# A change to a kernel

A Trainium2 kernel in raw Bass. Each change is traced through the code before it is run; then its result is given, and at the end why.

## The inputs

The reference program's inputs, by name, type and shape:

~~~text
x: float32 [4096, 256]
adj: float32 [4096, 4096]
L0_gnn_W: float32 [256, 256]
L1_gnn_weight: float32 [256, 256]
L1_gnn_bias: float32 [256]
L2_gnn_W: float32 [256, 256]
L2_gnn_b: float32 [256]
L3_gnn_W1: float32 [512, 256]
L3_gnn_W2: float32 [512, 256]
~~~

## The kernel

This version passes the check below. Parts that the changes do not touch are left out, as marked.

~~~python
from contextlib import ExitStack
import concourse.bass as bass
import numpy as np
from concourse import mybir
N = 4096
F = 256
P = 128
NB = N // P
GB = 4
NG = NB // GB
NC = NB // GB
GR = GB * P
FB = F // P
MW = 2 * F + 2
LO = F + 2
LN_EPS = 1e-5
ADJ_EPS = 1e-8
NORM_EPS = 1e-8
TINY = 1.2e-38
ADJ_SCALE = 256.0
W_SCALE = 64.0
P_SCALE = 4096.0
GN_SCALE = 64.0
LEAD = 3
PRE = -1
ATT = 2
SMALL_N = {PRE: F, 1: F, 2: F, 3: 2 * F, 4: 2 * F}
def build(nc, x, adj_t, w0, wg, bias_g, w2, bias_2, w3a, w3b, out):
    f32, f16 = mybir.dt.float32, mybir.dt.float16
    ALU, ACT = mybir.AluOpType, mybir.ActivationFunctionType
    ctx = ExitStack()
    with ctx:
        def sb(name, shape, dt):
            return ctx.enter_context(nc.sbuf_tensor(name, shape, dt))
        def pb(name, shape, dt):
            return ctx.enter_context(nc.psum_tensor(name, shape, dt))
        def sem(name):
            return ctx.enter_context(nc.semaphore(name))
        xres = sb("xres", [P, NB, F], f32)
        mov = [sb(f"mov{i}", [P, NB, MW], f16) for i in range(2)]
        shared = sb("shared", [P, 2 * FB * N // 2], f32)
        gnT = shared[:, :].bitcast(f16).rearrange("p (q n) -> p q n", q=2 * FB)
# ... lines 43 to 45 left out
        wraw = [shared[:, wofs[i]:wofs[i + 1]].rearrange("p (f n) -> p f n", f=FB) for i in range(5)]
# ... lines 47 to 50 left out
        adj = sb("adj", [P, 2, GB, GR], f32)
        ahi = sb("ahi", [P, 2, GB, GR], f16)
        alo = sb("alo", [P, 2, GB, GR], f16)
        expo = sb("expo", [P, GB, GR], f32)
        ev = sb("ev", [P, GB, F + 1], f32)
        o = sb("o", [P, GB, F], f32)
        hsp = sb("hsp", [P, 2, GB, F], f16)
        o2 = expo[:, 0:2, :].rearrange("p a n -> p (a n)").rearrange("p (b n) -> p b n", b=GB)
        hsp2 = expo[:, 2:4, :].rearrange("p a n -> p (a n)").bitcast(f16)\
            .rearrange("p (s b n) -> p s b n", s=2, b=GB)
        own = sb("own", [P, GB, F], f32)
        hT = sb("hT", [P, 2 * FB, GR], f16)
        bg = sb("bg", [P, F], f32)
        b2 = sb("b2", [P, F], f32)
        ident = sb("ident", [P, P], f16)
        diag = sb("diag", [P, NB], f32)
        d = sb("d", [P, NB], f32)
        dinv = sb("dinv", [P, NB], f32)
        dinv_w = sb("dinv_w", [P, NB], f32)
        neghalf = sb("neghalf", [P, NB], f32)
        stats = sb("stats", [P, GB, 6], f32)
# ... lines 72 to 86 left out
        psS = pb("psS", [P, 2, GR], f32)
        w0_loaded = sem("w0_loaded")
        w_loaded = sem("w_loaded")
        b_loaded = sem("b_loaded")
        diag_loaded = sem("diag_loaded")
        x_loaded = [sem(f"x_loaded{q}") for q in range(NG)]
        adj_loaded = [sem(f"adj_loaded{s}") for s in range(2)]
        stored = sem("stored")
        const_ready = sem("const_ready")
        ident_zero = sem("ident_zero")
        ones_ready = sem("ones_ready")
# ... lines 98 to 101 left out
        split_hi = sem("split_hi")
        split_ready = sem("split_ready")
        chunk_done = sem("chunk_done")
        sim_ready = sem("sim_ready")
        exp_ready = sem("exp_ready")
        num_ready = sem("num_ready")
        num_hi = sem("num_hi")
        num_split = sem("num_split")
        block_done = sem("block_done")
        acc_ready = sem("acc_ready")
# ... lines 112 to 142 left out
        gnT_ready = sem("gnT_ready")
        ALL = [0, 1, 2, 3, 4, 5]
        NORM = [PRE, 1, 2, 3]
        SMALL = [PRE, 1, 2, 3, 4]
        SELF = [0, 1]
        RES = [1, 2, 3, 5]
        SCALED = [1, 2, 3]
        DIRECT = [3, 4]
        MOVE = [PRE, 0, 1, 2, 3, 4]
        def at(passes, p, g, per=1, k=1):
            return (g + NG * passes.index(p)) * per + k
        PLAIN = [0, 1, 3, 4, 5]
        def chunk_no(p, g, c):
            return (g + NG * PLAIN.index(p)) * NC + c
        def all_chunk_no(p, g, c):
            return (g + NG * p) * NC + c
        def work(p, g):
            return (o2, hsp2, 1) if p == PRE and g % 2 else (o, hsp, 0)
        def small_bank(p, b):
            if SMALL_N[p] == 2 * F:
                return psW[:, :] if b % 2 == 0 else psS[:, 0, :]
            bank = psS[:, 1, :] if p == PRE and b >= 2 else psW
            return bank[:, (b % 2) * F:(b % 2 + 1) * F]
        block = ctx.enter_context(nc.Block())
        @block.sync
        def _(sp):
            def load(p, g, c, first=False):
                if not first:
                    q, h, e = (p, g, c - 2) if c >= 2 else ((p, g - 1, c + 6) if not isinstance(g, int) or g > 0
                                                            else (p - 1, NG - 1, c + 6))
                    if q == ATT:
                        sp.wait_ge(num_ready, h * NB + GB * (e + 1))
                    else:
                        sp.wait_ge(split_ready, chunk_no(q, h, e) + 1)
                row = (g * NC + c) * P if isinstance(g, int) else g * (NC * P) + c * P
                sp.dma_start(adj[:, c % 2, :, :].rearrange("p b n -> p (b n)"), adj_t[bass.ds(row, P), :])\
                    .then_inc(adj_loaded[c % 2], 16)
            def store(g):
                sp.wait_ge(x_ready, at(RES, 5, g))
                sp.dma_start(out[bass.ds(g * GR, GR), :].rearrange("(b p) n -> p b n", p=P),
                             xres[:, bass.ds(g * GB, GB), :]).then_inc(stored, 16)
            def group(p, g, first=False):
                for c in range(NC):
                    load(p, g, c, first and c < 2)
                    if p == 5 and c == 5 and not isinstance(g, int):
                        store(g - 1)
            sp.wait_ge(x_loaded[1], 16)
            for p in range(6):
                group(p, 0, first=p == 0)
                with sp.Fori(1, NG) as g:
                    group(p, g)
            store(NG - 1)
            sp.wait_ge(stored, 16 * NG)
        @block.gpsimd
        def _(pool):
            nc.gpsimd.memset(ident[:, :], 0.0).then_inc(ident_zero, 1)
            nc.gpsimd.memset(neghalf[:, :], -0.5).then_inc(const_ready, 1)
            pool.wait_ge(ident_zero, 1)
            nc.gpsimd.affine_select(out=ident[:, :], in_=ident[:, :], compare_op=ALU.not_equal, fill=1.0,
                                    base=0, pattern=[[-1, P]], channel_multiplier=1).then_inc(const_ready, 1)
            pool.wait_ge(const_ready, 2)
            def rstd_of(p, g, u=0):
                pool.wait_ge(var_ready, at(NORM, p, g))
                nc.gpsimd.tensor_tensor(out=rstd[:, u, :], in0=vare[:, u, :], in1=neghalf[:, 0:GB], op=ALU.pow)\
                    .then_inc(rstd_ready, 1)
            def tail(p, g):
                if p in SELF:
                    pool.wait_ge(mov_ready, at(MOVE, p - 1, g, GB, GB))
                    if not (isinstance(g, int) and p == 0):
                        pool.wait_ge(sum_ready, at(SELF, p, g, 1, 0))
                    rows = mov[p % 2][:, bass.ds(g * GB, GB), :]
                    nc.gpsimd.tensor_tensor(out=own[:, :, :], in0=rows[:, :, 0:F], in1=rows[:, :, LO:MW], op=ALU.add)\
                        .then_inc(own_ready, 1)
                if p == 0:
                    pool.wait_ge(row_ready, at([0], p, g, 2, 2))
                    nc.gpsimd.tensor_tensor(out=rowp[:, :], in0=rowc[:, :], in1=neghalf[:, 0:GB], op=ALU.pow)\
                        .then_inc(rowp_ready, 1)
                if p in NORM:
                    rstd_of(p, g)
                if p == 1:
                    for r in range(2):
                        pool.wait_ge(ssqc_ready, at([1], p, g, 2, r + 1))
                        nc.gpsimd.tensor_tensor(out=rnorm[:, 2 * r:2 * r + 2], in0=ssqc[:, 2 * r:2 * r + 2],
                                                in1=neghalf[:, 0:2], op=ALU.pow).then_inc(rnorm_ready, 1)
            with pool.Fori(0, NG, 2) as g:
                rstd_of(PRE, g, 0)
                rstd_of(PRE, g + 1, 1)
            pool.wait_ge(diag_one, 1)
            nc.gpsimd.tensor_tensor(out=d[:, :], in0=diag[:, :], in1=neghalf[:, :], op=ALU.pow).then_inc(d_ready, 1)
            for p in [0, 1, 2, 3]:
                if p == 0:
                    tail(0, 0)
                    with pool.Fori(1, NG) as g:
                        tail(p, g)
                else:
                    with pool.Fori(0, NG) as g:
                        tail(p, g)
        @block.tensor
        def _(pe):
# ... lines 242 to 250 left out
            def bank_free(p, g, b):
                if isinstance(g, int) and g == 0:
                    if p > 0:
                        pe.wait_ge(ev_ready, at(ALL, p - 1, NG - 1, GB, b + 1))
                else:
                    pe.wait_ge(ev_ready, at(ALL, p, g - 1, GB, b + 1))
# ... lines 257 to 270 left out
            def transposes(r, hsp):
                for q in range(2 * FB):
                    for b in range(2):
                        last = nc.tensor.transpose(psT[:, q, b * P:(b + 1) * P],
                                                   hsp[:, q // FB, 2 * r + b, (q % FB) * P:(q % FB + 1) * P],
                                                   ident[:, :])
                return last
            def small(p, g, r):
# ... lines 279 to 295 left out
                for b in range(2):
                    rows = slice((2 * r + b) * P, (2 * r + b + 1) * P)
                    to = small_bank(p, 2 * r + b)
                    for f in range(FB):
                        nc.tensor.matmul(to, hT[:, f, rows], whi[:, f, :], start=f == 0, stop=False)
                        nc.tensor.matmul(to, hT[:, f, rows], wlo[:, f, :], start=False, stop=False)
                        last = nc.tensor.matmul(to, hT[:, FB + f, rows], whi[:, f, :], start=False,
                                                stop=f == FB - 1)
                last.then_inc(small_ready, 1)
            def turn_gn(p, g, r):
                pe.wait_ge(gn_ready, at([1], p, g, GB, 2 * r + 2))
                if r == 0:
                    pe.wait_ge(hT_ready, at(SMALL, p, g, 2, 2))
                else:
                    pe.wait_ge(gnT_ready, at([1], p, g, 2, 1))
                transposes(r, hsp).then_inc(gn_turned, 1)
            def step(name, p, g):
                if name == "T0":
                    turn(p, g, 0)
                elif name == "W0T1":
                    small(p, g, 0)
                    turn(p, g, 1)
                elif name == "W1":
                    small(p, g, 1)
                elif p == 1:
                    turn_gn(p, g, int(name[1]))
            PLACES = {(3, 2): "T0", (4, 0): "W0T1", (5, 0): "W1", (6, 0): "G0", (6, 2): "G1"}
            ATT_PLACES = {10: "T0", 12: "W0T1", 15: "W1", 18: "G0", 20: "G1"}
            def moving_there(p, g, c):
                if isinstance(g, int) and g == 0:
                    pe.wait_ge(mov_ready, at(MOVE, p - 1, c, GB, 4))
            def group(p, g, tp, tg):
                for c in range(NC):
                    pe.wait_ge(split_ready, chunk_no(p, g, c) + 1)
                    moving_there(p, g, c)
                    for b in range(GB):
                        if c == 0:
                            bank_free(p, g, b)
                        for k in range(GB):
                            last = product(p, g, c, b, k, c == 0 and k == 0, c == NC - 1 and k == GB - 1)
                        if c == NC - 1:
                            last.then_inc(acc_ready, 1)
                        elif b == GB - 1:
                            last.then_inc(chunk_done, 1)
                        if tp in SMALL and tp != PRE and (c, b) in PLACES:
                            step(PLACES[c, b], tp, tg)
                        if tp == PRE and c + 2 < NC and b < 3:
                            step(["T0", "W0T1", "W1"][b], PRE, c + 2)
            def cosines(g, c, k, n):
                if isinstance(g, int) and g == 0 and k == 0:
                    pe.wait_ge(gnT_ready, at([1], 1, c, 2, 2))
                if not (isinstance(n, int) and n < 2):
                    pe.wait_ge(exp_ready, n - 1)
                jb = GB * c + k
                rows = bass.ds(g * GR, GR)
                for f in range(FB):
                    hi, lo = gnT[:, f, jb * P:(jb + 1) * P], gnT[:, FB + f, jb * P:(jb + 1) * P]
                    mhi, mlo = gnT[:, f, rows], gnT[:, FB + f, rows]
                    nc.tensor.matmul(psS[:, k % 2, :], hi, mhi, start=f == 0, stop=False)
                    nc.tensor.matmul(psS[:, k % 2, :], hi, mlo, start=False, stop=False)
                    last = nc.tensor.matmul(psS[:, k % 2, :], lo, mhi, start=False, stop=f == FB - 1)
                last.then_inc(sim_ready, 1)
            def att_group(g, tp, tg, last_group=False):
                for j in range(NB):
                    ahead = j + LEAD
                    if ahead < NB:
                        cosines(g, ahead // GB, ahead % GB, g * NB + ahead)
                    elif not last_group:
                        cosines(g + 1, 0, ahead - NB, g * NB + ahead)
                    pe.wait_ge(num_split, g * NB + j + 1)
                    if j % GB == 0:
                        moving_there(ATT, g, j // GB)
                    for b in range(GB):
                        if j == 0:
                            bank_free(ATT, g, b)
                        last = product(ATT, g, j // GB, b, j % GB, j == 0, j == NB - 1)
                        if j == NB - 1:
                            last.then_inc(acc_ready, 1)
                        elif b == GB - 1:
                            last.then_inc(block_done, 1)
                    if j in ATT_PLACES:
                        step(ATT_PLACES[j], tp, tg)
            pe.wait_ge(const_ready, 2)
            pe.wait_ge(w_ready, 1)
            pe.wait_ge(ones_ready, 2)
            for g in range(2):
                for s in ["T0", "W0T1", "W1"]:
                    step(s, PRE, g)
            for p in range(6):
                if p == 1:
                    pe.wait_ge(w_ready, 2)
                if p == ATT:
                    for k in range(LEAD):
                        cosines(0, 0, k, k)
                    att_group(0, 1, NG - 1)
                    with pe.Fori(1, NG - 1) as g:
                        att_group(g, ATT, g - 1)
                    att_group(NG - 1, ATT, NG - 2, last_group=True)
                else:
                    group(p, 0, p - 1, NG - 1)
                    with pe.Fori(1, NG) as g:
                        group(p, g, p, g - 1)
        @block.scalar
        def _(act):
            for q in range(NG):
                if q == 1:
                    act.dma_start(wraw[0], w0).then_inc(w0_loaded, 16)
                act.dma_start(xres[:, GB * q:GB * (q + 1), :].rearrange("p b n -> p (b n)"),
                              x[q * P:(q + 1) * P, :]).then_inc(x_loaded[q], 16)
            for src, dst in zip([wg, w2, w3a, w3b], wraw[1:]):
                act.dma_start(dst, src).then_inc(w_loaded, 16)
            with nc.allow_non_contiguous_dma(reason="the diagonal's elements lie apart"):
                row = GB * GR
                for r in range(GB):
                    src = bass.AP(adj_t.tensor, r * (GR + P), [[row + 1, P], [(NC + 1) * P * row, NG]])
                    act.dma_start(diag[:, :].rearrange("p (q r) -> p q r", r=GB)[:, :, r], src)\
                        .then_inc(diag_loaded, 16)
            act.dma_start(bg[:, :], bias_g[0:1, :].to_broadcast([P, F])).then_inc(b_loaded, 16)
            act.dma_start(b2[:, :], bias_2[0:1, :].to_broadcast([P, F])).then_inc(b_loaded, 16)
            def hi_of_weights(part, loaded, count):
                act.wait_ge(loaded, count)
                nc.scalar.activation(wsp[:, 0, part], shared[:, part], ACT.Copy, scale=W_SCALE).then_inc(w_hi, 1)
            def split(p, g, c):
                act.wait_ge(adj_loaded[c % 2], (all_chunk_no(p, g, 0) // 2 + c // 2 + 1) * 16
                            if isinstance(g, int) else (g + NG * p) * (16 * NC // 2) + (c // 2 + 1) * 16)
                first = isinstance(g, int) and g == 0
                if c >= 2:
                    act.wait_ge(chunk_done, at(PLAIN, p, g, NC - 1, c - 1))
                elif not (first and p == 0):
                    if c == 1:
                        act.wait_ge(acc_ready, at(ALL, p, g, GB, 0))
                    elif first and p == ATT + 1:
                        act.wait_ge(block_done, (NB - 1) * (NG - 1) + NB - GB)
                    else:
                        act.wait_ge(chunk_done, at(PLAIN, p, g, NC - 1, 0))
                nc.scalar.activation(ahi[:, c % 2, :, :], adj[:, c % 2, :, :], ACT.Copy, scale=ADJ_SCALE)\
                    .then_inc(split_hi, 1)
# ... lines 433 to 451 left out
            def blocks(g, b, n=1):
                return bass.ds(g * GB + b, n)
            def hi_of_t(p, g):
                act.wait_ge(sum_ready, at(SELF, p, g))
                act.wait_ge(d_ready, 1)
                for b in range(GB):
                    nc.scalar.activation(mov[1][:, blocks(g, b), 0:F], o[:, b, :], ACT.Copy, scale=d[:, blocks(g, b)])\
                        .then_inc(mov_hi, 1)
# ... lines 460 to 491 left out
            def small_out(p, b):
                return small_bank(p, b)[:, -F:]
# ... lines 494 to 512 left out
            def keep_gnT(p, g, r):
                act.wait_ge(gn_turned, at([1], p, g, 2, r + 1))
                nc.scalar.activation(gnT[:, :, bass.ds(g * GR + 2 * P * r, 2 * P)], psT[:, :, :], ACT.Copy)\
                    .then_inc(gnT_ready, 1)
            def stage(name, p, g):
                if name == "ev":
                    evacuate(p, g)
                elif name == "h":
                    if p == 0:
                        hi_of_t(p, g)
                    elif p in SMALL:
                        hi_of_h(p, g)
                elif p in SMALL and name == "T0":
                    keep_hT(p, g, 0)
                elif p in SMALL and name == "W0":
                    hi_of_small(p, g, 0)
                elif p in SMALL and name == "T1":
                    keep_hT(p, g, 1)
                elif p in SMALL and name == "W1":
                    hi_of_small(p, g, 1)
                elif p == 1 and name in ("n0", "n1"):
                    hi_of_gn(p, g, int(name[1]))
                elif p == 1 and name in ("g0", "g1"):
                    keep_gnT(p, g, int(name[1]))
            PLACES = {0: ["ev"], 3: ["h"], 4: ["T0"], 5: ["W0", "T1", "n0"], 6: ["W1", "n1"], 7: ["g0", "g1"]}
            ATT_PLACES = {2: ["ev"], 10: ["h"], 14: ["T0"], 16: ["W0", "T1"], 17: ["n0"], 19: ["W1"],
                          20: ["n1"], 22: ["g0"], 24: ["g1"]}
            def group(p, g, tp, tg):
                for c in range(NC):
                    split(p, g, c)
                    for name in PLACES.get(c, []):
                        stage(name, tp, tg)
            def exponential(g, j):
                act.wait_ge(sim_ready, g * NB + j + 1)
                if not (isinstance(g, int) and g == 0 and j < GB):
                    act.wait_ge(num_split, g * NB + j + 1 - GB)
                nc.scalar.activation(expo[:, j % GB, :], psS[:, j % 2, :], ACT.Exp,
                                     scale=1.0 / (GN_SCALE * GN_SCALE)).then_inc(exp_ready, 1)
            def hi_of_numerators(g, j):
                act.wait_ge(num_ready, g * NB + j + 1)
                if isinstance(g, int) and g == 0 and j < 2 * GB:
                    if j == 0:
                        act.wait_ge(chunk_done, 2 * NG * (NC - 1))
                    elif j == GB:
                        act.wait_ge(acc_ready, 2 * NG * GB)
                elif j >= 2 * GB:
                    act.wait_ge(block_done, g * (NB - 1) + j + 1 - 2 * GB)
                elif j == 2 * GB - 1:
                    act.wait_ge(acc_ready, at(ALL, ATT, g, GB, 0))
                else:
                    act.wait_ge(block_done, (g - 1) * (NB - 1) + NB + j + 1 - 2 * GB)
                nc.scalar.activation(ahi[:, (j // GB) % 2, j % GB, :], expo[:, j % GB, :], ACT.Copy, scale=P_SCALE)\
                    .then_inc(num_hi, 1)
            def att_group(g, tp, tg):
                for j in range(NB):
                    exponential(g, j)
                    if not (isinstance(g, int) and g == 0 and j == 0):
                        hi_of_numerators(g, j - 1)
                    for name in ATT_PLACES.get(j, []):
                        stage(name, tp, tg)
            hi_of_weights(slice(0, wofs[1]), w0_loaded, 16)
            stage("h", PRE, 0)
# ... lines 575 to 582 left out
            for p in range(6):
                if p == ATT:
                    act.wait_ge(dinv_ready, 2 * NG)
                    att_group(0, 1, NG - 1)
                    with act.Fori(1, NG) as g:
                        att_group(g, ATT, g - 1)
                    hi_of_numerators(NG - 1, NB - 1)
                else:
                    if p > 0:
# ... lines 592 to 596 left out
        def _(dve):
            for i in range(2):
                nc.vector.memset(mov[i][:, :, F:LO], 1.0).then_inc(ones_ready, 1)
            def blocks(g, b, n=1):
                return bass.ds(g * GB + b, n)
            def split(p, g, c):
                dve.wait_ge(split_hi, chunk_no(p, g, c) + 1)
                nc.vector.scalar_tensor_tensor(alo[:, c % 2, :, :].rearrange("p b n -> p (b n)"),
                                               adj[:, c % 2, :, :].rearrange("p b n -> p (b n)"), ADJ_SCALE,
                                               ahi[:, c % 2, :, :].rearrange("p b n -> p (b n)"),
                                               ALU.mult, ALU.subtract).then_inc(split_ready, 1)
            def epilogue(p, g):
                dve.wait_ge(ev_ready, at(ALL, p, g, GB, GB))
                if p in SELF:
                    dve.wait_ge(own_ready, at(SELF, p, g))
# ... lines 612 to 691 left out
            def small_out(p, b):
                return small_bank(p, b)[:, -F:]
# ... lines 694 to 701 left out
            def guard_norm(p, g, r):
                dve.wait_ge(ssq_ready, at([1], p, g, GB, 2 * r + 2))
                nc.vector.tensor_scalar(ssqc[:, 2 * r:2 * r + 2], ssq[:, 2 * r:2 * r + 2], NORM_EPS * NORM_EPS, None,
                                        ALU.max).then_inc(ssqc_ready, 1)
            def lo_of_gn(p, g, r):
                for b in (2 * r, 2 * r + 1):
                    dve.wait_ge(gn_hi, at([1], p, g, GB, 2 * r + 2))
                    nc.vector.scalar_tensor_tensor(hsp[:, 1, b, :], small_out(p, b), rnorm[:, b:b + 1],
                                                   hsp[:, 0, b, :], ALU.mult, ALU.subtract).then_inc(gn_ready, 1)
            def stage(name, p, g):
                if name == "epi":
                    epilogue(p, g)
                elif name == "x" and p in RES:
                    residual(p, g)
                elif name == "norm" and p in NORM:
                    normalise(p, g)
                elif name == "stats" and p in NORM:
                    norm_stats(p, g)
                elif name == "h":
                    if p == 0:
                        lo_of_t(p, g)
                    elif p in SMALL:
                        lo_of_h(p, g)
                elif p in SMALL and name == "W0":
                    if p == 1:
                        guard_norm(p, g, 0)
                    lo_of_small(p, g, 0)
                elif p in SMALL and name == "W1":
                    if p == 1:
                        guard_norm(p, g, 1)
                    lo_of_small(p, g, 1)
                elif p == 1 and name in ("n0", "n1"):
                    lo_of_gn(p, g, int(name[1]))
            PLACES = {1: ["epi"], 2: ["x", "stats"], 3: ["norm", "h"], 5: ["W0", "n0"], 6: ["W1", "n1"]}
            ATT_PLACES = {4: ["epi"], 6: ["x"], 7: ["stats"], 9: ["norm"], 10: ["h"], 16: ["W0"], 17: ["n0"],
                          19: ["W1"], 20: ["n1"]}
            def group(p, g, tp, tg):
                for c in range(NC):
                    split(p, g, c)
                    for name in PLACES.get(c, []):
                        stage(name, tp, tg)
            def numerators(g, j):
                c = j // GB
                if j % GB == 0:
                    dve.wait_ge(adj_loaded[c % 2], (ATT * NG + g) * (16 * NC // 2) + (c // 2 + 1) * 16)
                dve.wait_ge(exp_ready, g * NB + j + 1)
                nc.vector.scalar_tensor_tensor(expo[:, j % GB, :], adj[:, c % 2, j % GB, :], ADJ_EPS,
                                               expo[:, j % GB, :], ALU.add, ALU.mult).then_inc(num_ready, 1)
            def lo_of_numerators(g, j):
                dve.wait_ge(num_hi, g * NB + j + 1)
                nc.vector.scalar_tensor_tensor(alo[:, (j // GB) % 2, j % GB, :], expo[:, j % GB, :], P_SCALE,
                                               ahi[:, (j // GB) % 2, j % GB, :], ALU.mult, ALU.subtract)\
                    .then_inc(num_split, 1)
            def att_group(g, tp, tg):
                for j in range(NB):
                    numerators(g, j)
                    if not (isinstance(g, int) and g == 0 and j == 0):
                        lo_of_numerators(g, j - 1)
                    for name in ATT_PLACES.get(j, []):
                        stage(name, tp, tg)
            def lo_of_weights(part, n):
                dve.wait_ge(w_hi, n)
                nc.vector.scalar_tensor_tensor(wsp[:, 1, part], shared[:, part], W_SCALE, wsp[:, 0, part],
                                               ALU.mult, ALU.subtract).then_inc(w_ready, 1)
            for name, q in [("stats", 0), ("stats", 1), ("norm", 0), ("h", 0)]:
                stage(name, PRE, q)
# ... lines 768 to 779 left out
            dve.wait_ge(diag_loaded, 16 * GB)
            nc.vector.tensor_scalar(diag[:, :], diag[:, :], 1.0, None, ALU.add).then_inc(diag_one, 1)
            dve.wait_ge(b_loaded, 32)
            for p in range(6):
                if p == ATT:
                    dve.wait_ge(dinv_ready, 2 * NG)
                    att_group(0, 1, NG - 1)
                    with dve.Fori(1, NG) as g:
                        att_group(g, ATT, g - 1)
                    lo_of_numerators(NG - 1, NB - 1)
                else:
                    if p > 0:
# ... lines 792 to 796 left out
def kernel(x, adj, L0_gnn_W, L1_gnn_weight, L1_gnn_bias, L2_gnn_W, L2_gnn_b, L3_gnn_W1, L3_gnn_W2):
    import concourse.bacc as bacc
    from concourse.bass_utils import run_bass_kernel_spmd
    def rows_on_partitions(w):
        return w.reshape(-1, P, w.shape[1]).transpose(1, 0, 2)
    def halves(w):
        return rows_on_partitions(np.concatenate([w[:F], w[F:]], axis=1))
# ... lines 804 to 811 left out
        "w3a": halves(np.asarray(L3_gnn_W1)),
        "w3b": halves(np.asarray(L3_gnn_W2)),
    }
    nc = bacc.Bacc("TRN2", target_bir_lowering=False, num_devices=1)
    aps = {}
    for name, a in arrays.items():
        arrays[name] = np.ascontiguousarray(a)
        aps[name] = nc.dram_tensor(f"in_{name}", a.shape, mybir.dt.from_np(a.dtype), kind="ExternalInput").ap()
    out = nc.dram_tensor("out", (N, F), mybir.dt.float32, kind="ExternalOutput").ap()
    build(nc, out=out, **aps)
    r = run_bass_kernel_spmd(nc, [{f"in_{name}": a for name, a in arrays.items()}], core_ids=[0])
    return r.results[0]["out"]
~~~

## The check

Each version is built for the chip and then run in the instruction-level simulator with its race detector on. The run must end, and the outputs must be finite and agree with the reference within bounds. A version can fail by a data race, a semaphore race, a deadlock, NaN or inf, wrong values, a read of memory that it has not written, or a refusal by the build. The simulator fills memory that was never written with NaN and refuses most reads of bytes that still belong to an earlier tile.

## Change 1, to the kernel above

~~~diff
--- before.py
+++ after.py
@@ -22,10 +22,13 @@
 P_SCALE = 4096.0
 GN_SCALE = 64.0
 LEAD = 3
+HALF = GB // 2
+NH = NB // HALF
+NUMS = 3
 PRE = -1
 ATT = 2
 SMALL_N = {PRE: F, 1: F, 2: F, 3: 2 * F, 4: 2 * F}
-def build(nc, x, adj_t, w0, wg, bias_g, w2, bias_2, w3a, w3b, out):
+def build(nc, x, adj_t, w0, wg, bias_g, w2, bias_2, w3a, w3b, sent, out):
     f32, f16 = mybir.dt.float32, mybir.dt.float16
     ALU, ACT = mybir.AluOpType, mybir.ActivationFunctionType
     ctx = ExitStack()
@@ -51,18 +54,19 @@
         adj = sb("adj", [P, 2, GB, GR], f32)
         ahi = sb("ahi", [P, 2, GB, GR], f16)
         alo = sb("alo", [P, 2, GB, GR], f16)
-        expo = sb("expo", [P, GB, GR], f32)
+        expo = sb("expo", [P, 4, HALF * GR], f32)
+        nums = sb("nums", [P, NUMS, GR], f32)
         ev = sb("ev", [P, GB, F + 1], f32)
         o = sb("o", [P, GB, F], f32)
         hsp = sb("hsp", [P, 2, GB, F], f16)
-        o2 = expo[:, 0:2, :].rearrange("p a n -> p (a n)").rearrange("p (b n) -> p b n", b=GB)
-        hsp2 = expo[:, 2:4, :].rearrange("p a n -> p (a n)").bitcast(f16)\
-            .rearrange("p (s b n) -> p s b n", s=2, b=GB)
+        o2 = expo[:, 0, :].rearrange("p (b n) -> p b n", b=GB)
+        hsp2 = expo[:, 1, :].bitcast(f16).rearrange("p (s b n) -> p s b n", s=2, b=GB)
         own = sb("own", [P, GB, F], f32)
         hT = sb("hT", [P, 2 * FB, GR], f16)
         bg = sb("bg", [P, F], f32)
         b2 = sb("b2", [P, F], f32)
         ident = sb("ident", [P, P], f16)
+        ident32 = sb("ident32", [P, P], f32)
         diag = sb("diag", [P, NB], f32)
         d = sb("d", [P, NB], f32)
         dinv = sb("dinv", [P, NB], f32)
@@ -91,6 +95,9 @@
         diag_loaded = sem("diag_loaded")
         x_loaded = [sem(f"x_loaded{q}") for q in range(NG)]
         adj_loaded = [sem(f"adj_loaded{s}") for s in range(2)]
+        half_loaded = [sem(f"half_loaded{q}") for q in range(4)]
+        exp_sent = [sem(f"exp_sent{q}") for q in range(4)]
+        exp_back = [sem(f"exp_back{q}") for q in range(4)]
         stored = sem("stored")
         const_ready = sem("const_ready")
         ident_zero = sem("ident_zero")
@@ -102,8 +109,8 @@
         split_hi = sem("split_hi")
         split_ready = sem("split_ready")
         chunk_done = sem("chunk_done")
+        exp_ready = sem("exp_ready")
         sim_ready = sem("sim_ready")
-        exp_ready = sem("exp_ready")
         num_ready = sem("num_ready")
         num_hi = sem("num_hi")
         num_split = sem("num_split")
@@ -154,8 +161,29 @@
         PLAIN = [0, 1, 3, 4, 5]
         def chunk_no(p, g, c):
             return (g + NG * PLAIN.index(p)) * NC + c
-        def all_chunk_no(p, g, c):
-            return (g + NG * p) * NC + c
+        def computed(g, j):
+            return j >= GB * g
+        def is_sent(g, H):
+            return H >= NH // NC * (g + 1)
+        def exp_no(g, j):
+            return sum(NB - GB * h for h in range(g)) + j - GB * g + 1
+        def sent_no(g, H):
+            return sum(is_sent(a, b) and b % 4 == H % 4 and (a, b) <= (g, H) for a in range(NG) for b in range(NH))
+        def back_no(g, H):
+            return sum(not computed(a, HALF * b) and b % 4 == H % 4 and (a, b) <= (g, H)
+                       for a in range(NG) for b in range(NH))
+        def exp_slot_free(eng, g, H):
+            g, H = (g, H - 4) if H >= 4 else (g - 1, H - 4 + NH)
+            if g < 0:
+                return
+            if computed(g, HALF * H):
+                eng.wait_ge(num_ready, g * NB + HALF * (H + 1))
+                if is_sent(g, H):
+                    eng.wait_ge(exp_sent[H % 4], 32 * sent_no(g, H))
+            else:
+                eng.wait_ge(sim_ready, g * NB + HALF * (H + 1))
+        def sent_rows(g, c):
+            return 2 * P * (sum(NC - 1 - h for h in range(g)) + c - g - 1)
         def work(p, g):
             return (o2, hsp2, 1) if p == PRE and g % 2 else (o, hsp, 0)
         def small_bank(p, b):
@@ -166,6 +194,9 @@
         block = ctx.enter_context(nc.Block())
         @block.sync
         def _(sp):
+            def load_x(q):
+                sp.dma_start(xres[:, GB * q:GB * (q + 1), :].rearrange("p b n -> p (b n)"),
+                             x[q * P:(q + 1) * P, :]).then_inc(x_loaded[q], 16)
             def load(p, g, c, first=False):
                 if not first:
                     q, h, e = (p, g, c - 2) if c >= 2 else ((p, g - 1, c + 6) if not isinstance(g, int) or g > 0
@@ -174,7 +205,7 @@
                         sp.wait_ge(num_ready, h * NB + GB * (e + 1))
                     else:
                         sp.wait_ge(split_ready, chunk_no(q, h, e) + 1)
-                row = (g * NC + c) * P if isinstance(g, int) else g * (NC * P) + c * P
+                row = g * (NC * P) + c * P
                 sp.dma_start(adj[:, c % 2, :, :].rearrange("p b n -> p (b n)"), adj_t[bass.ds(row, P), :])\
                     .then_inc(adj_loaded[c % 2], 16)
             def store(g):
@@ -186,21 +217,59 @@
                     load(p, g, c, first and c < 2)
                     if p == 5 and c == 5 and not isinstance(g, int):
                         store(g - 1)
-            sp.wait_ge(x_loaded[1], 16)
+            def send(g, H):
+                sp.wait_ge(exp_ready, exp_no(g, HALF * H + HALF - 1))
+                k = H % 2 * HALF
+                rows = sent_rows(g, H // 2)
+                to = sent[rows:rows + 2 * P, k * GR // 2:(k + HALF) * GR // 2]
+                for e in range(2):
+                    sp.dma_start(to[e * P:(e + 1) * P, :].rearrange("p (b n) -> p b n", b=HALF),
+                                 expo[:, H % 4, :].rearrange("p (b n) -> p b n", b=HALF)[:, :, e * GR // 2:(e + 1) * GR // 2])\
+                        .then_inc(exp_sent[H % 4], 16)
+            def att_half(g, H):
+                c = H // 2
+                if g == 0 and H < 4:
+                    sp.wait_ge(split_ready, chunk_no(ATT - 1, NG - 1, NC - 2 + c) + 1)
+                else:
+                    sp.wait_ge(num_ready, g * NB + HALF * (H - 3))
+                row = (g * NC + c) * P
+                cols = slice(H % 2 * HALF * GR, (H % 2 + 1) * HALF * GR)
+                sp.dma_start(adj[:, c % 2, H % 2 * HALF:(H % 2 + 1) * HALF, :].rearrange("p b n -> p (b n)"),
+                             adj_t[row:row + P, cols]).then_inc(half_loaded[H % 4], 16)
+                if not computed(g, HALF * H):
+                    exp_slot_free(sp, g, H)
+                    for a in range(2):
+                        sp.wait_ge(exp_sent[(2 * g + a) % 4], 32 * sent_no(c, 2 * g + a))
+                    rows = sent_rows(c, g) + H % 2 * P
+                    sp.dma_start(expo[:, H % 4, :], sent[rows:rows + P, :]).then_inc(exp_back[H % 4], 16)
+            for q in range(1, NG):
+                load_x(q)
+            sp.wait_ge(x_loaded[0], 16)
             for p in range(6):
-                group(p, 0, first=p == 0)
-                with sp.Fori(1, NG) as g:
-                    group(p, g)
+                if p == ATT:
+                    for g in range(NG):
+                        for H in range(NH):
+                            before = (g, H - 4) if H >= 4 else (g - 1, H - 4 + NH)
+                            if before[0] >= 0 and is_sent(*before):
+                                send(*before)
+                            att_half(g, H)
+                else:
+                    group(p, 0, first=p == 0)
+                    with sp.Fori(1, NG) as g:
+                        group(p, g)
             store(NG - 1)
             sp.wait_ge(stored, 16 * NG)
         @block.gpsimd
         def _(pool):
             nc.gpsimd.memset(ident[:, :], 0.0).then_inc(ident_zero, 1)
             nc.gpsimd.memset(neghalf[:, :], -0.5).then_inc(const_ready, 1)
-            pool.wait_ge(ident_zero, 1)
+            nc.gpsimd.memset(ident32[:, :], 0.0).then_inc(ident_zero, 1)
+            pool.wait_ge(ident_zero, 2)
+            nc.gpsimd.affine_select(out=ident32[:, :], in_=ident32[:, :], compare_op=ALU.not_equal, fill=1.0,
+                                    base=0, pattern=[[-1, P]], channel_multiplier=1).then_inc(const_ready, 1)
             nc.gpsimd.affine_select(out=ident[:, :], in_=ident[:, :], compare_op=ALU.not_equal, fill=1.0,
                                     base=0, pattern=[[-1, P]], channel_multiplier=1).then_inc(const_ready, 1)
-            pool.wait_ge(const_ready, 2)
+            pool.wait_ge(const_ready, 3)
             def rstd_of(p, g, u=0):
                 pool.wait_ge(var_ready, at(NORM, p, g))
                 nc.gpsimd.tensor_tensor(out=rstd[:, u, :], in0=vare[:, u, :], in1=neghalf[:, 0:GB], op=ALU.pow)\
@@ -320,7 +389,7 @@
                 elif p == 1:
                     turn_gn(p, g, int(name[1]))
             PLACES = {(3, 2): "T0", (4, 0): "W0T1", (5, 0): "W1", (6, 0): "G0", (6, 2): "G1"}
-            ATT_PLACES = {10: "T0", 12: "W0T1", 15: "W1", 18: "G0", 20: "G1"}
+            ATT_PLACES = [{10: "T0", 12: "W0T1", 15: "W1", 18: "G0", 20: "G1"}, {19: "T0", 22: "W0T1", 26: "W1"}]
             def moving_there(p, g, c):
                 if isinstance(g, int) and g == 0:
                     pe.wait_ge(mov_ready, at(MOVE, p - 1, c, GB, 4))
@@ -341,27 +410,41 @@
                             step(PLACES[c, b], tp, tg)
                         if tp == PRE and c + 2 < NC and b < 3:
                             step(["T0", "W0T1", "W1"][b], PRE, c + 2)
-            def cosines(g, c, k, n):
-                if isinstance(g, int) and g == 0 and k == 0:
-                    pe.wait_ge(gnT_ready, at([1], 1, c, 2, 2))
-                if not (isinstance(n, int) and n < 2):
-                    pe.wait_ge(exp_ready, n - 1)
-                jb = GB * c + k
-                rows = bass.ds(g * GR, GR)
+            def similarity(g, j):
+                n = g * NB + j
+                before = (g, j - 2) if j >= 2 else (g - 1, j - 2 + NB)
+                if before[0] >= 0:
+                    if computed(*before):
+                        pe.wait_ge(exp_ready, exp_no(*before))
+                    else:
+                        pe.wait_ge(num_ready, n - 1)
+                if computed(g, j):
+                    cosines(g, j).then_inc(sim_ready, 1)
+                    return
+                H = j // HALF
+                pe.wait_ge(exp_back[H % 4], 16 * back_no(g, H))
+                half = expo[:, H % 4, :].rearrange("p (b n) -> p b n", b=GB)
+                for b in range(GB):
+                    last = nc.tensor.transpose(psS[:, j % 2, b * P:(b + 1) * P],
+                                               half[:, b, (j % HALF) * P:(j % HALF + 1) * P], ident32[:, :])
+                last.then_inc(sim_ready, 1)
+            def cosines(g, j):
+                if g == 0 and j % GB == 0:
+                    pe.wait_ge(gnT_ready, at([1], 1, j // GB, 2, 2))
+                rows = slice(g * GR, (g + 1) * GR)
                 for f in range(FB):
-                    hi, lo = gnT[:, f, jb * P:(jb + 1) * P], gnT[:, FB + f, jb * P:(jb + 1) * P]
+                    hi, lo = gnT[:, f, j * P:(j + 1) * P], gnT[:, FB + f, j * P:(j + 1) * P]
                     mhi, mlo = gnT[:, f, rows], gnT[:, FB + f, rows]
-                    nc.tensor.matmul(psS[:, k % 2, :], hi, mhi, start=f == 0, stop=False)
-                    nc.tensor.matmul(psS[:, k % 2, :], hi, mlo, start=False, stop=False)
-                    last = nc.tensor.matmul(psS[:, k % 2, :], lo, mhi, start=False, stop=f == FB - 1)
-                last.then_inc(sim_ready, 1)
-            def att_group(g, tp, tg, last_group=False):
+                    nc.tensor.matmul(psS[:, j % 2, :], hi, mhi, start=f == 0, stop=False)
+                    nc.tensor.matmul(psS[:, j % 2, :], hi, mlo, start=False, stop=False)
+                    last = nc.tensor.matmul(psS[:, j % 2, :], lo, mhi, start=False, stop=f == FB - 1)
+                return last
+            def att_group(g, tp, tg):
                 for j in range(NB):
-                    ahead = j + LEAD
-                    if ahead < NB:
-                        cosines(g, ahead // GB, ahead % GB, g * NB + ahead)
-                    elif not last_group:
-                        cosines(g + 1, 0, ahead - NB, g * NB + ahead)
+                    if j + LEAD < NB:
+                        similarity(g, j + LEAD)
+                    elif g < NG - 1:
+                        similarity(g + 1, j + LEAD - NB)
                     pe.wait_ge(num_split, g * NB + j + 1)
                     if j % GB == 0:
                         moving_there(ATT, g, j // GB)
@@ -373,9 +456,9 @@
                             last.then_inc(acc_ready, 1)
                         elif b == GB - 1:
                             last.then_inc(block_done, 1)
-                    if j in ATT_PLACES:
-                        step(ATT_PLACES[j], tp, tg)
-            pe.wait_ge(const_ready, 2)
+                    if j in ATT_PLACES[g > 0]:
+                        step(ATT_PLACES[g > 0][j], tp, tg)
+            pe.wait_ge(const_ready, 3)
             pe.wait_ge(w_ready, 1)
             pe.wait_ge(ones_ready, 2)
             for g in range(2):
@@ -385,23 +468,19 @@
                 if p == 1:
                     pe.wait_ge(w_ready, 2)
                 if p == ATT:
-                    for k in range(LEAD):
-                        cosines(0, 0, k, k)
-                    att_group(0, 1, NG - 1)
-                    with pe.Fori(1, NG - 1) as g:
-                        att_group(g, ATT, g - 1)
-                    att_group(NG - 1, ATT, NG - 2, last_group=True)
+                    for j in range(LEAD):
+                        similarity(0, j)
+                    for g in range(NG):
+                        att_group(g, *((ATT, g - 1) if g else (1, NG - 1)))
                 else:
                     group(p, 0, p - 1, NG - 1)
                     with pe.Fori(1, NG) as g:
                         group(p, g, p, g - 1)
         @block.scalar
         def _(act):
-            for q in range(NG):
-                if q == 1:
-                    act.dma_start(wraw[0], w0).then_inc(w0_loaded, 16)
-                act.dma_start(xres[:, GB * q:GB * (q + 1), :].rearrange("p b n -> p (b n)"),
-                              x[q * P:(q + 1) * P, :]).then_inc(x_loaded[q], 16)
+            act.dma_start(xres[:, 0:GB, :].rearrange("p b n -> p (b n)"), x[0:P, :]).then_inc(x_loaded[0], 16)
+            act.dma_start(wraw[0], w0).then_inc(w0_loaded, 16)
+            act.wait_ge(x_loaded[0], 16)
             for src, dst in zip([wg, w2, w3a, w3b], wraw[1:]):
                 act.dma_start(dst, src).then_inc(w_loaded, 16)
             with nc.allow_non_contiguous_dma(reason="the diagonal's elements lie apart"):
@@ -416,8 +495,7 @@
                 act.wait_ge(loaded, count)
                 nc.scalar.activation(wsp[:, 0, part], shared[:, part], ACT.Copy, scale=W_SCALE).then_inc(w_hi, 1)
             def split(p, g, c):
-                act.wait_ge(adj_loaded[c % 2], (all_chunk_no(p, g, 0) // 2 + c // 2 + 1) * 16
-                            if isinstance(g, int) else (g + NG * p) * (16 * NC // 2) + (c // 2 + 1) * 16)
+                act.wait_ge(adj_loaded[c % 2], at(PLAIN, p, g, 16 * NC // 2, (c // 2 + 1) * 16))
                 first = isinstance(g, int) and g == 0
                 if c >= 2:
                     act.wait_ge(chunk_done, at(PLAIN, p, g, NC - 1, c - 1))
@@ -535,40 +613,45 @@
                 elif p == 1 and name in ("g0", "g1"):
                     keep_gnT(p, g, int(name[1]))
             PLACES = {0: ["ev"], 3: ["h"], 4: ["T0"], 5: ["W0", "T1", "n0"], 6: ["W1", "n1"], 7: ["g0", "g1"]}
-            ATT_PLACES = {2: ["ev"], 10: ["h"], 14: ["T0"], 16: ["W0", "T1"], 17: ["n0"], 19: ["W1"],
-                          20: ["n1"], 22: ["g0"], 24: ["g1"]}
+            ATT_PLACES = [{2: ["ev"], 10: ["h"], 14: ["T0"], 16: ["W0", "T1"], 17: ["n0"], 19: ["W1"],
+                           20: ["n1"], 22: ["g0"], 24: ["g1"]},
+                          {2: ["ev"], 17: ["h"], 23: ["T0"], 26: ["W0", "T1"], 30: ["W1"]}]
             def group(p, g, tp, tg):
                 for c in range(NC):
                     split(p, g, c)
                     for name in PLACES.get(c, []):
                         stage(name, tp, tg)
             def exponential(g, j):
+                H = j // HALF
+                if j % HALF == 0:
+                    exp_slot_free(act, g, H)
                 act.wait_ge(sim_ready, g * NB + j + 1)
-                if not (isinstance(g, int) and g == 0 and j < GB):
-                    act.wait_ge(num_split, g * NB + j + 1 - GB)
-                nc.scalar.activation(expo[:, j % GB, :], psS[:, j % 2, :], ACT.Exp,
+                nc.scalar.activation(expo[:, H % 4, (j % HALF) * GR:(j % HALF + 1) * GR], psS[:, j % 2, :], ACT.Exp,
                                      scale=1.0 / (GN_SCALE * GN_SCALE)).then_inc(exp_ready, 1)
             def hi_of_numerators(g, j):
-                act.wait_ge(num_ready, g * NB + j + 1)
-                if isinstance(g, int) and g == 0 and j < 2 * GB:
-                    if j == 0:
-                        act.wait_ge(chunk_done, 2 * NG * (NC - 1))
-                    elif j == GB:
-                        act.wait_ge(acc_ready, 2 * NG * GB)
-                elif j >= 2 * GB:
-                    act.wait_ge(block_done, g * (NB - 1) + j + 1 - 2 * GB)
-                elif j == 2 * GB - 1:
-                    act.wait_ge(acc_ready, at(ALL, ATT, g, GB, 0))
-                else:
-                    act.wait_ge(block_done, (g - 1) * (NB - 1) + NB + j + 1 - 2 * GB)
-                nc.scalar.activation(ahi[:, (j // GB) % 2, j % GB, :], expo[:, j % GB, :], ACT.Copy, scale=P_SCALE)\
+                n = g * NB + j
+                act.wait_ge(num_ready, n + 1)
+                if n == 0:
+                    act.wait_ge(chunk_done, 2 * NG * (NC - 1))
+                elif n == GB:
+                    act.wait_ge(acc_ready, 2 * NG * GB)
+                elif n >= 2 * GB:
+                    if (n - 2 * GB) % NB == NB - 1:
+                        act.wait_ge(acc_ready, at(ALL, ATT, g, GB, 0))
+                    else:
+                        before = n - 2 * GB
+                        act.wait_ge(block_done, before // NB * (NB - 1) + before % NB + 1)
+                nc.scalar.activation(ahi[:, (j // GB) % 2, j % GB, :], nums[:, n % NUMS, :], ACT.Copy, scale=P_SCALE)\
                     .then_inc(num_hi, 1)
             def att_group(g, tp, tg):
                 for j in range(NB):
-                    exponential(g, j)
-                    if not (isinstance(g, int) and g == 0 and j == 0):
+                    if computed(g, j):
+                        exponential(g, j)
+                    if j > 0:
                         hi_of_numerators(g, j - 1)
-                    for name in ATT_PLACES.get(j, []):
+                    elif g > 0:
+                        hi_of_numerators(g - 1, NB - 1)
+                    for name in ATT_PLACES[g > 0].get(j, []):
                         stage(name, tp, tg)
             hi_of_weights(slice(0, wofs[1]), w0_loaded, 16)
             stage("h", PRE, 0)
@@ -583,9 +666,8 @@
             for p in range(6):
                 if p == ATT:
                     act.wait_ge(dinv_ready, 2 * NG)
-                    att_group(0, 1, NG - 1)
-                    with act.Fori(1, NG) as g:
-                        att_group(g, ATT, g - 1)
+                    for g in range(NG):
+                        att_group(g, *((ATT, g - 1) if g else (1, NG - 1)))
                     hi_of_numerators(NG - 1, NB - 1)
                 else:
                     if p > 0:
@@ -733,31 +815,42 @@
                 elif p == 1 and name in ("n0", "n1"):
                     lo_of_gn(p, g, int(name[1]))
             PLACES = {1: ["epi"], 2: ["x", "stats"], 3: ["norm", "h"], 5: ["W0", "n0"], 6: ["W1", "n1"]}
-            ATT_PLACES = {4: ["epi"], 6: ["x"], 7: ["stats"], 9: ["norm"], 10: ["h"], 16: ["W0"], 17: ["n0"],
-                          19: ["W1"], 20: ["n1"]}
+            ATT_PLACES = [{4: ["epi"], 6: ["x"], 7: ["stats"], 9: ["norm"], 10: ["h"], 16: ["W0"], 17: ["n0"],
+                           19: ["W1"], 20: ["n1"]},
+                          {4: ["epi"], 8: ["x"], 11: ["stats"], 14: ["norm"], 17: ["h"], 26: ["W0"], 30: ["W1"]}]
             def group(p, g, tp, tg):
                 for c in range(NC):
                     split(p, g, c)
                     for name in PLACES.get(c, []):
                         stage(name, tp, tg)
             def numerators(g, j):
-                c = j // GB
-                if j % GB == 0:
-                    dve.wait_ge(adj_loaded[c % 2], (ATT * NG + g) * (16 * NC // 2) + (c // 2 + 1) * 16)
-                dve.wait_ge(exp_ready, g * NB + j + 1)
-                nc.vector.scalar_tensor_tensor(expo[:, j % GB, :], adj[:, c % 2, j % GB, :], ADJ_EPS,
-                                               expo[:, j % GB, :], ALU.add, ALU.mult).then_inc(num_ready, 1)
+                n, H = g * NB + j, j // HALF
+                if j % HALF == 0:
+                    dve.wait_ge(half_loaded[H % 4], 16 * (g * NH // 4 + H // 4 + 1))
+                if n >= NUMS:
+                    dve.wait_ge(num_split, n - NUMS + 1)
+                if computed(g, j):
+                    dve.wait_ge(exp_ready, exp_no(g, j))
+                    e = expo[:, H % 4, (j % HALF) * GR:(j % HALF + 1) * GR]
+                else:
+                    dve.wait_ge(sim_ready, n + 1)
+                    e = psS[:, j % 2, :]
+                nc.vector.scalar_tensor_tensor(nums[:, n % NUMS, :], adj[:, (j // GB) % 2, j % GB, :], ADJ_EPS, e,
+                                               ALU.add, ALU.mult).then_inc(num_ready, 1)
             def lo_of_numerators(g, j):
-                dve.wait_ge(num_hi, g * NB + j + 1)
-                nc.vector.scalar_tensor_tensor(alo[:, (j // GB) % 2, j % GB, :], expo[:, j % GB, :], P_SCALE,
+                n = g * NB + j
+                dve.wait_ge(num_hi, n + 1)
+                nc.vector.scalar_tensor_tensor(alo[:, (j // GB) % 2, j % GB, :], nums[:, n % NUMS, :], P_SCALE,
                                                ahi[:, (j // GB) % 2, j % GB, :], ALU.mult, ALU.subtract)\
                     .then_inc(num_split, 1)
             def att_group(g, tp, tg):
                 for j in range(NB):
                     numerators(g, j)
-                    if not (isinstance(g, int) and g == 0 and j == 0):
+                    if j > 0:
                         lo_of_numerators(g, j - 1)
-                    for name in ATT_PLACES.get(j, []):
+                    elif g > 0:
+                        lo_of_numerators(g - 1, NB - 1)
+                    for name in ATT_PLACES[g > 0].get(j, []):
                         stage(name, tp, tg)
             def lo_of_weights(part, n):
                 dve.wait_ge(w_hi, n)
@@ -783,9 +876,8 @@
             for p in range(6):
                 if p == ATT:
                     dve.wait_ge(dinv_ready, 2 * NG)
-                    att_group(0, 1, NG - 1)
-                    with dve.Fori(1, NG) as g:
-                        att_group(g, ATT, g - 1)
+                    for g in range(NG):
+                        att_group(g, *((ATT, g - 1) if g else (1, NG - 1)))
                     lo_of_numerators(NG - 1, NB - 1)
                 else:
                     if p > 0:
@@ -812,12 +904,13 @@
         "w3a": halves(np.asarray(L3_gnn_W1)),
         "w3b": halves(np.asarray(L3_gnn_W2)),
     }
-    nc = bacc.Bacc("TRN2", target_bir_lowering=False, num_devices=1)
+    nc = bacc.Bacc("TRN2", target_bir_lowering=False, num_devices=1, dynamic_dma_scratch_size=1024)
     aps = {}
     for name, a in arrays.items():
         arrays[name] = np.ascontiguousarray(a)
         aps[name] = nc.dram_tensor(f"in_{name}", a.shape, mybir.dt.from_np(a.dtype), kind="ExternalInput").ap()
     out = nc.dram_tensor("out", (N, F), mybir.dt.float32, kind="ExternalOutput").ap()
-    build(nc, out=out, **aps)
+    sent = nc.dram_tensor("sent", (NC * (NC - 1) * P, 2 * GR), mybir.dt.float32, kind="Internal").ap()
+    build(nc, sent=sent, out=out, **aps)
     r = run_bass_kernel_spmd(nc, [{f"in_{name}": a for name, a in arrays.items()}], core_ids=[0])
     return r.results[0]["out"]
~~~

### Trace

1. Hunks in order.
- Constants HALF=2, NH=16, NUMS=3; `build` takes a DRAM tensor `sent`.
- `expo` becomes [P,4,1024] f32; `nums` [P,3,512] f32 and `ident32` are new; `o2`, `hsp2` move to expo slots 0 and 1.
- New semaphores `half_loaded`, `exp_sent`, `exp_back` (4 each); helpers `computed`, `is_sent`, `exp_no`, `sent_no`, `back_no`, `exp_slot_free`, `sent_rows`.
- SP loads x 1..7, and in ATT loads adj by halves, sends expo to DRAM and fetches it back. Pool builds `ident32`; const_ready reaches 3.
- PE: `similarity` either computes cosines or transposes fetched tiles into psS. ATT is unrolled on all engines.
- ACT: exponentials only for computed blocks; adj_loaded thresholds count plain passes only.
- DVE: numerators go to `nums`, from expo or psS.
- DMA scratch falls to 1024; `sent` is (7168, 1024) f32.

2. Space. Growth is expo 8192 + nums 6144 + ident32 512 = 14848 bytes per partition. The Trainium skill's SBUF page puts the DMA-descriptor scratch at 16 KiB per partition; cutting it to 1024 frees 15360 if the argument is per partition. Growth is 512 bytes below what is freed. That scratch serves descriptors of GpSimd DMAs, and every printed DMA is on SP or ACT. Full total depends on omitted lines.

3. Views. o2 needs 4*256 = 1024 f32, one slot. hsp2 needs 2*4*256 = 2048 f16, one slot. Both match.

4. Start-up. Both memsets reach ident_zero 2 before either affine_select; neghalf and the two selects give const_ready 3, and pool and PE wait for 3. All of ident32 is written before a transpose. x group 0 comes from ACT, 1..7 from SP, each on its own semaphore.

5. adj halves. Slot H%4 is overwritten after `num_ready >= g*NB + HALF*(H-3)`. (0,4): 2, numerators 0 and 1, those of H=0. (1,0): 26, the end of (0,12), the last user of slot 0. (7,15): 248, through j=23, the end of H=11. For g=0, H<4 the wait is split_ready of chunk 6 or 7 of pass 1; correct parity. DVE waits 16*(4g+H//4+1), four loads per slot per group. Pass 3 restarts with `num_ready` 252 and 256. Its adj_loaded count omits ATT: `at(PLAIN, p, g, 64, ...)` gives (0+16)*64+16 for pass 3 chunk 0, matching 16 earlier plain groups of 4 loads.

6. Sent layout: could a tile return transposed wrongly? Group g, chunk c>g: expo holds rows of block b on partitions and 512 columns of group g. `to` row e*128+p, column b*256+n' receives column e*256+n'. Rows total 28*256 = 7168; the last base is 256*27. On return, group c and chunk g, half e: `sent_rows(c, g) + H % 2 * P` picks that e. `half[:, b, (j%2)*128:...]` has partition p = row in block b of the current group and n' = row of block j. Transposing gives partition n', column b*128+p: exactly [j row, group column]. hi·hi + hi·lo + lo·hi is symmetric under exchange, so values agree. In, identity and out are all f32.

7. DRAM ordering. Reading needs both halves a=0,1 for all columns; SP waits `32 * sent_no(c, 2*g+a)`, two DMAs of 16 each. Could a later send fill the count early? A later occupant of the same expo slot passes `exp_slot_free`, which waits for the full count of the earlier send, so sends on one semaphore do not overlap. Send (6,14) is issued at SP (7,2), before its read at (7,12). First read: (1,0) wants (0,2),(0,3), issued at (0,6),(0,7).

8. expo reuse. At (0,6) ACT waits num_ready 6 and exp_sent[2]>=32; SP has already issued that send after exp_ready 6. At (1,2) the old content is (0,14): num_ready 30 and the send, issued at SP (1,2). A fetched occupant is released by sim_ready, which the final transpose raises; the TensorE page says matmuls complete in order. exp_back has one transfer outstanding per slot by the same chain.

9. psS banks. `similarity(g,j)` writes bank j%2 after block j-2 was read: exp_ready if computed, else num_ready >= n-1, meaning numerator n-2. For g=1, j=4: before is j=2, fetched, threshold 35 = numerators through n=34. For j=6, before is 4, exp_no(1,4)=33. ACT and DVE never share a bank with a writer. DVE takes only one PSUM input, which the VectorE/PSUM rules allow.

10. nums. Writing n waits num_split n-2, so lo of n-3 is complete, and lo itself waited num_hi. Both readers of the slot are covered.

11. ahi/alo counts. n=8: block_done 1. n=39: (39-8)%32=31, so acc_ready (1+16)*4=68, group 0 finished. n=40: before=32, block_done 32. n=255: before=247, 7*31+24=241. All fit 31 increments per group.

12. Deadlock. PE iteration j issues similarity j+3, needing exp or numerator j+1, then waits num_split j+1. DVE numerator j+1 needs num_split j-1 only and sim j+1, issued earlier. ACT in iteration j+1 gives exp and hi of j. At a boundary, PE (g,0) waits ev from ACT iteration 2; that needs numerator 1 and sims 0..3, whose fetches need num_ready 32g-6 and 32g-4. No cycle. SP reaches (g,H) after numerator 2H-7, while PE asks for that fetch at j=2H-3, so SP is never waiting on PE work behind it.

13. Trailing stages for g>0: h at 17, PE T0 at 19, ACT T0 at 23, PE W0T1 at 22 (needs ACT 23, whose sim 23 came at PE 20), ACT W0/T1 at 26 (sim 26 from PE 23), PE W1 at 26, ACT W1 at 30. PE 26 needs num_split 27, from ACT 27 and DVE 27, behind stage 26 work that hangs on PE 22. Forward everywhere. G0/G1 act only for p=1, kept in group 0; gnT of chunk 7 is wanted at PE 25, after G1 at 20 and ACT 24.

14. Omitted bodies (product, turn, evacuate, the h stages) now get integer g in ATT; they already receive integers on other paths. They are left out, and nothing printed breaks.

15. Weighing: the riskiest new access is the fetch from `sent` into expo, closed by `sp.wait_ge(exp_sent[(2 * g + a) % 4], 32 * sent_no(c, 2 * g + a))` and `exp_slot_free`. The remaining risk is the tight SBUF space and the omitted helpers. The forecast is a pass.

Verdict before the run: it passes the check (chance of passing: 83 in 100).

### Result

The version passed the check.

## Why change 1 passed

A near version failed with a data race:

~~~text
RaceCondition: Single-core race (core 0)
WRITE(nums) without proper synchronization with prior op READ(nums) which is DVE instruction #577, but this WRITE is only synchronized with DVE instructions through #576.
Prior Instruction I-15135 : DVE TensorScalarPtr wait:S[num_hi]>=1 out=[dt.float16@alo_set:[[4096, 128], [1, 512]]] in=[dt.float32@nums_set:[[1536, 128], [1, 512]], 4096, dt.float16@ahi_set:[[4096, 128], [1, 512]]] op0=AluOpType.mult reverse0=False op1=AluOpType.subtract reverse1=False apply_transpose=False is_tensor_scalar_addr=False is_scalar_tensor_tensor=True is_tensor_tensor_scan=False negate_second_output=False  update:S[num_split]++1
[cut]
~~~

From that version to this one:

~~~diff
--- before.py
+++ after.py
@@ -828,4 +828,6 @@
                 if j % HALF == 0:
                     dve.wait_ge(half_loaded[H % 4], 16 * (g * NH // 4 + H // 4 + 1))
+                if n >= NUMS:
+                    dve.wait_ge(num_split, n - NUMS + 1)
                 if computed(g, j):
                     dve.wait_ge(exp_ready, exp_no(g, j))
~~~

The place that could most easily break is the three-slot buffer `nums`. DVE writes slot `n % NUMS` in `numerators`, and DVE itself reads that slot again in `lo_of_numerators`. Block n reuses the slot of block n-3, and `dve.wait_ge(num_split, n - NUMS + 1)` waits for n-2 increments, so the lo parts of blocks 0 to n-3 have finished. Each lo part had waited for `num_hi`, so ACT's read of the slot is behind it as well.

The near version lacks this wait. The message names I-15135, the read with `S[num_hi]>=1` that increments `num_split`: the lo part of block 0. The write is not named by id; it is likely the numerator of block 3, the first to return to slot 0. DVE issues num0, num1, lo0, num2, lo1, num3. lo1 waits for hi1, which waited for num1, so DVE is ordered only behind num1. That fits "through #576" with the read at #577.

The message decides the rule: issue order on DVE does not count as completion of an earlier read. The old kernel wrote each numerator over its exponential in place, and ACT's `act.wait_ge(num_split, g * NB + j + 1 - GB)` guarded reuse. For an early overwrite after a same-engine read, harm on a chip is not run; the VectorE page measures only read-after-write.

The trace in hindsight. The forecast was right. One phrase of step 1 is false: ATT is not unrolled on all engines, for GpSimd still runs pass 2 in `with pool.Fori(0, NG) as g:`; the forecast does not rest on it. Step 10 decided it: "n waits num_split n-2, so lo of n-3 is complete" is the wait whose absence fails in the near version. The step does not say that the old reader and the new writer are both on DVE, the pair for which the wait is needed, since issue order alone does not cover it. Step 2 left the space total open, and step 14 rested on left-out bodies (`product`, `turn`, `evacuate`, the h stages). The pass settles both for the build and the simulator, and shows that the waits of steps 7 and 12 suffice there.

To carry over. When an in-place buffer becomes a small ring that one engine both writes and reads, check that a wait or an explicit drain orders the write for block n after the last read of block n minus the ring's size, even when that read was issued earlier on the same engine.
